# A change to a kernel

A Trainium2 kernel in raw Bass. Each change is traced through the code before it is run; then its result is given, and at the end why.

## The inputs

The reference program's inputs, by name, type and shape:

~~~text
x: float32 [1250, 1024]
src: int32 [20000]
dst: int32 [20000]
L0_gnn_ln_in_g: float32 [1024]
L0_gnn_ln_in_b: float32 [1024]
L0_gnn_W1: float32 [1024, 512]
L0_gnn_b1: float32 [512]
L0_gnn_W2: float32 [512, 256]
L0_gnn_b2: float32 [256]
L0_gnn_layer_Wa: float32 [3, 256, 256]
L0_gnn_layer_ba: float32 [3, 256]
L0_gnn_layer_Wb: float32 [3, 256, 256]
L0_gnn_layer_bb: float32 [3, 256]
L0_gnn_layer_ng: float32 [3, 256]
L0_gnn_layer_nb: float32 [3, 256]
L0_gnn_Wd1: float32 [256, 512]
L0_gnn_bd1: float32 [512]
L0_gnn_Wd2: float32 [512, 1024]
L0_gnn_bd2: float32 [1024]
L0_gnn_out_g: float32 [1024]
L0_gnn_out_b: float32 [1024]
L1_gnn_W_self0: float32 [1024, 1024]
L1_gnn_W_neigh0: float32 [1024, 1024]
L1_gnn_b0: float32 [1024]
L1_gnn_W_self1: float32 [1024, 1024]
L1_gnn_W_neigh1: float32 [1024, 1024]
L1_gnn_b1: float32 [1024]
~~~

## The kernel

This version passes the check below. Parts that the changes do not touch are left out, as marked.

~~~python
import concourse.bass as bass
from concourse import mybir
ALU = mybir.AluOpType
ACT = mybir.ActivationFunctionType
AX = mybir.AxisListType
F32 = mybir.dt.float32
F32R = mybir.dt.float32r
BF16 = mybir.dt.bfloat16
F16 = mybir.dt.float16
I32 = mybir.dt.int32
N, E = 1250, 20000
D, H, B, LAYERS = 1024, 512, 256, 3
NT = 125
T = N // NT
EC = 125
C = E // EC
PAIRS = T // 2
KD, KH, KB = D // 128, H // 128, B // 128
CH = 418
NCH = -(-N // CH)
NW = CH * NCH
EPS = 1e-5
HALVES = ((0, 0), (0, 1), (1, 0))
EXACT_COUNTS = 2 ** 12
EP = 80
DW = 50
WINDOWS = N // DW
KEYS = DW * T
GROUP = 2 * NT // DW
STATIC = 7
VISITS = STATIC + 1
# ... lines 32 to 34 left out
class Map:
    def __init__(self, nc, start):
        self.nc, self.at = nc, start
    def __call__(self, name, shape, dt):
        size = 2 if dt in (BF16, F16) else 4
        for n in shape[1:]:
            size *= n
        t = self.nc.alloc_sbuf_tensor_at(name, list(shape), dt, offset=self.at)
        self.at += -(-size // 32) * 32
        return t
def newton_rstd(dve, done, count, rstd, var_eps, root, scratch):
    dve.reciprocal(rstd, root).then_inc(done, 1)
    dve.wait_ge(done, count + 1)
    dve.tensor_tensor(scratch, rstd, rstd, ALU.mult).then_inc(done, 1)
    dve.wait_ge(done, count + 2)
    dve.tensor_tensor(scratch, scratch, var_eps, ALU.mult).then_inc(done, 1)
    dve.wait_ge(done, count + 3)
    dve.tensor_scalar(scratch, scratch, -0.5, 1.5, ALU.mult, ALU.add).then_inc(done, 1)
    dve.wait_ge(done, count + 4)
    dve.tensor_tensor(rstd, rstd, scratch, ALU.mult).then_inc(done, 1)
    dve.wait_ge(done, count + 5)
# ... lines 56 to 73 left out
def graph_block(nc, block, sem, io, s):
    RING, HT, NE = 12, T // 2, NT + 1
    dst_in, src_in, table_in, visit_in, consts_in = (sem("dst_in"), sem("src_in"), sem("table_in"),
        sem("visit_in"), sem("consts_in"))
    x_in = [sem("x_in0"), sem("x_in1")]
    w_in, w_hi, w_ready = [sem("gw_in0"), sem("gw_in1")], sem("gw_hi"), sem("gw_ready")
# ... lines 80 to 85 left out
    hot_ready, hot_free = sem("hot_ready"), sem("hot_free")
    more_visit, more_picked, more_picks, more_tab, more_ready, more_free = (sem("more_visit"), sem("more_picked"),
        sem("more_picks"), sem("more_tab"), sem("more_ready"), sem("more_free"))
    counts_out = sem("counts_out")
    stat_step, var_ready, root_ready, norm_step, norm_ready = (sem("stat_step"), sem("var_ready"), sem("root_ready"),
        sem("norm_step"), sem("norm_ready"))
    xhat_ready, xhat_read, xt_affine, xt_hi, xt_split = (sem("xhat_ready"), sem("xhat_read"), sem("xt_affine"),
        sem("xt_hi"), sem("xt_split"))
    z1_mm, z1_relu, z1_hi, z1_split = sem("z1_mm"), sem("z1_relu"), sem("z1_hi"), sem("z1_split")
    at_stored, eye_added = [sem("at_stored0"), sem("at_stored1")], sem("eye_added")
    padded, places_set = sem("padded"), sem("places_set")
    at = Map(nc, s.work_at)
# ... lines 98 to 100 left out
    hot_keys = at("hot_keys", [128, RING, KEYS], BF16)
    hot_src = at("hot_src", [128, RING, 128], BF16)
    z1_f32 = at("z1_f32", [128, KH, 2 * NE], F32)
    assert at.at <= s.ring_at, at.at - s.ring_at
    at = Map(nc, s.ring_at + 8192)
    more_keys = at("more_keys", [128, GROUP, KEYS], BF16)
    more_src = at("more_src", [128, GROUP, 128], BF16)
    offsets = at("offsets", [128, 2, WINDOWS, VISITS], F32)
    assert at.at <= s.stage_at
    at = Map(nc, s.stage_at)
# ... lines 111 to 113 left out
    tab = at("tab", [128, 2, WINDOWS, VISITS], F32)
# ... lines 115 to 121 left out
    var_eps, root, rstd, shift, scratch = [at(n, [128, 2], F32) for n in ("var_eps", "root", "rstd", "shift", "scratch")]
    trips_i = at("trips_i", [128, PAIRS], I32)
    iota = at("iota", [128, KEYS], F16)
    assert at.at <= nc.sbuf_usable_end, at.at - nc.sbuf_usable_end
    at = Map(nc, s.wide_at)
    w_f32 = [at(f"w_f32_{n}", [128, 1024], F32) for n in range(KD // 2 + 1)]
# ... lines 128 to 134 left out
    cols = at("range_cols", [128, 2], F32)
# ... lines 136 to 138 left out
    assert at.at <= s.wide_at + 8 * NW * KH
    ps_counts, ps_x, ps_z1 = s.banks[0:GROUP], s.banks[5:7], [s.banks[b] for b in (7, 5, 6, 7)]
    def node_cols(p, n=2):
        return slice(2 * p * NT, 2 * p * NT + n * NT)
    def rows_slot(p, u):
        return 1 if u else 2 * (p % 2)
    def tile_halves(p):
# ... lines 146 to 151 stand in the diff
        sp.dma_start(src_i[0:EP, :, :].rearrange("p j e -> p (j e)"), io["src_chunks"]).then_inc(src_in, 16)
        sp.dma_start(visit_ids[0:1, :, :].rearrange("p g v -> p (g v)"), io["visit_ids"]).then_inc(visit_in, 16)
        sp.dma_start(iota[:, :], io["iota"]).then_inc(visit_in, 16)
# ... lines 155 to 161 left out
        def load_rows(p):
            for u in range(2):
                sp.wait_ge(xhat_ready, 2 * p + u - 1)
                t = 2 * p + u
                sp.dma_start(x_rows[u][:, :], io["x"][t * NT:t * NT + 128, :]).then_inc(x_in[u], 16)
        load_rows(1)
        for p in range(PAIRS):
            if p + 2 < PAIRS:
                load_rows(p + 2)
            sp.wait_ge(counts_out, 2 * GROUP * (p + 1))
            if p >= 2:
# ... lines 173 to 178 stand in the diff
        def take_root(p):
            act.wait_ge(var_ready, p + 1)
            act.activation(root[0:NT, :], var_eps[0:NT, :], ACT.Sqrt).then_inc(root_ready, 1)
        def normalize(p, u):
            t = 2 * p + u
            act.wait_ge(norm_ready, p + 1)
            act.wait_ge(x_in[u], 16 * (p + 1))
            if p > 0:
                act.wait_ge(xhat_read, t - 1)
            act.activation(xhat[u][0:NT, :], x_rows[u][0:NT, :], ACT.Identity, bias=shift[0:NT, u:u + 1],
                           scale=rstd[0:NT, u:u + 1]).then_inc(xhat_ready, 1)
        def affine(p, u):
# ... lines 191 to 194 left out
            for k in range(KD):
                act.activation(xt_f32[:, k, :], ps_x[k // 4][:, (k % 4) * NT:(k % 4 + 1) * NT], ACT.Identity,
                               bias=s.ln_gb[:, 1, k:k + 1], scale=s.ln_gb[:, 0, k:k + 1]).then_inc(xt_affine, 1)
# ... lines 198 to 301 left out
    def _(dve):
# ... lines 303 to 306 left out
        def statistics(p):
# ... lines 308 to 314 left out
            dve.tensor_scalar(var_eps[0:NT, :], mean_var[0:NT, :, 1], EPS, None, ALU.add).then_inc(var_ready, 1)
        def normalizer(p):
            dve.wait_ge(var_ready, p + 1)
            dve.wait_ge(root_ready, p + 1)
            newton_rstd(dve, norm_step, 5 * p, rstd[0:NT, :], var_eps[0:NT, :], root[0:NT, :], scratch[0:NT, :])
# ... lines 320 to 330 stand in the diff
            with dve.Fori(first_trip, last_trip) as trip:
                dve.tensor_scalar(visits[0:EP, own], visits[0:EP, own], 1.0, None, ALU.add).then_inc(more_visit, 1)
                dve.wait_ge(more_visit, trip)
                dve.tensor_scalar(more_pick[0:EP, 0, :], visits[0:EP, own], chunk_ids[0:EP, 0:1], None, ALU.is_equal)
                dve.tensor_scalar(more_pick[0:EP, 1, :], visits[0:EP, own], chunk_ids[0:EP, 1:2], None, ALU.is_equal)\
# ... lines 336 to 432 left out
        for p in range(PAIRS):
            for j in range(GROUP):
# ... lines 435 to 443 left out
                if p == 0:
# ... lines 445 to 448 left out
                    if j == 3:
# ... lines 450 to 455 stand in the diff
            for j in range(GROUP):
                visit(n, GROUP * p + j, STATIC - 1)
                n += 1
            if p + 2 < PAIRS:
# ... lines 460 to 468 left out
    def _(pe):
        def turn_norm(p, u):
            t = 2 * p + u
            pe.wait_ge(xhat_ready, t + 1)
            if t > 0:
                pe.wait_ge(xt_affine, KD * t)
            if p + u > 1:
                pe.wait_ge(z1_relu, KH * (p + u - 1) - 1)
            for k in range(KD):
                mm = pe.transpose(ps_x[k // 4][:, (k % 4) * NT:(k % 4 + 1) * NT],
# ... lines 479 to 487 stand in the diff
            for q in range(2):
                for j in range(2):
                    mm = pe.matmul(out[0:EC, q * width:(q + 1) * width], keys[q][0:EP, j, :], chosen(j),
                                   start=(j == 0), stop=(j == 1))
            return mm
        def more(p, first_trip, last_trip):
            with pe.Fori(first_trip, last_trip) as trip:
# ... lines 495 to 499 left out
                for j in range(GROUP):
                    mm = pe.matmul(ps_counts[j][:, 0:KEYS], more_src[0:EC, j, :], more_keys[0:EC, j, :],
                                   start=False, stop=False)
                mm.then_inc(more_free, 1)
        def dense(p):
# ... lines 505 to 507 left out
            own = slice(p % 2, p % 2 + 2)
# ... lines 509 to 560 left out
def encoder_block(nc, block, sem, io, s):
    w_in, w_hi, w_ready, w_free = sem("w_in"), sem("w_hi"), sem("w_ready"), sem("w_free")
    wd_in = [sem(f"wd_in{k}") for k in range(3)]
    wd_hi, wd_ready = sem("wd_hi"), sem("wd_ready")
# ... lines 565 to 567 left out
    z_mm, z_out, z_hi, z_split = sem("z_mm"), sem("z_out"), sem("z_hi"), sem("z_split")
    g_mm, g_hi, g_lo = sem("g_mm"), sem("g_hi"), sem("g_lo")
    b_mm, b_added, b_step, b_root, b_norm = (sem("b_mm"), sem("b_added"), sem("b_step"), sem("b_root"),
        sem("b_norm"))
    b_stats, b_var = sem("b_stats"), sem("b_var")
    t_mm, t_out, h_added, h_hi, h_ready = sem("t_mm"), sem("t_out"), sem("h_added"), sem("h_hi"), sem("h_ready")
    x_copied, x_summed = sem("x_copied"), sem("x_summed")
    at = Map(nc, s.stage_at)
    w_f32 = at("w_f32", [128, 1024], F32)
# ... lines 577 to 583 left out
    deg_parts = nc.alloc_sbuf_tensor_at("deg_parts", [128, T, NT], F32, offset=at.at)
    degrees = nc.alloc_sbuf_tensor_at("degrees", [128, NT], F32, offset=at.at + 4 * T * 128)
    zb = at("zb", [128, T, B], F32)
    assert at.at <= nc.sbuf_usable_end, at.at - nc.sbuf_usable_end
    at = Map(nc, s.work_at)
    ht = at("ht", [128, 2, KB, NW], F32R)
    zt = at("zt", [128, 2, KB, NW], F32R)
    gn = at("gn", [128, 2, T, B], F32R)
# ... lines 592 to 597 stand in the diff
    UNITS = UNIT_B1 + LAYERS - 1
    SLOT = [0, 1, 0, 1, 0]
    FREED = [0, 0, 1, 2, 3]
    ZC = KB * NCH
    TILES = [0] + [min(T, (c + 1) * CH // NT) for c in range(NCH)]
    GROUPS = list(zip(TILES, TILES[1:]))
    ROOTS = len(GROUPS)
    assert GROUPS == [(0, 3), (3, 6), (6, 10)]
# ... lines 606 to 709 left out
        def roots(i, group):
            lo, hi = GROUPS[group]
            act.wait_ge(b_var, ROOTS * i + group + 1)
            act.activation(b_rt[0:NT, lo:hi], b_ve[0:NT, lo:hi], ACT.Sqrt).then_inc(b_root, 1)
# ... lines 714 to 797 left out
        def normalize(i, group):
            lo, hi = GROUPS[group]
            dve.wait_ge(b_var, ROOTS * i + group + 1)
            dve.wait_ge(b_root, ROOTS * i + group + 1)
            newton_rstd(dve, b_step, (T + 5 * ROOTS) * i + hi + 5 * group, b_rs[0:NT, lo:hi], b_ve[0:NT, lo:hi],
                        b_rt[0:NT, lo:hi], b_scr[0:NT, lo:hi])
            for t in range(lo, hi):
                dve.tensor_scalar(zb[0:NT, t, :], zb[0:NT, t, :], b_mv[0:NT, t, 0:1], b_rs[0:NT, t:t + 1],
                                  ALU.subtract, ALU.mult).then_inc(b_norm, 1)
# ... lines 807 to 871 left out
    def _(pe):
# ... lines 873 to 913 left out
        def turn(i, lo, hi):
            for t in range(lo, hi):
                pe.wait_ge(b_norm, T * i + t + 1)
                if t >= 2:
                    pe.wait_ge(t_out, KB * (T * i + t - 1))
                for k in range(KB):
                    mm = pe.transpose(ps_t[t % 2][:, k * NT:(k + 1) * NT], zb[0:NT, t, k * 128:(k + 1) * 128],
                                      s.ident[0:NT, 0:NT])
                mm.then_inc(t_mm, 1)
# ... lines 923 to 932 left out
        def layer(i, last):
# ... lines 934 to 947 left out
            if last:
                last_dense(0)
                turn(i, 6, T)
                for c in range(1, NCH):
# ... lines 952 to 954 left out
            turn(i, 6, T)
            next_g(i, 6, T)
# ... lines 957 to 965 stand in the diff
                       lambda h, k: s.wide[:, h, k, cols], KH)
            mm.then_inc(z_mm, 1)
        pe.wait_ge(z_mm, ZC)
        pe.sem_inc(w_free, 1)
        pe.wait_ge(deg_summed, 1)
        pe.transpose(ps_t[1][0:NT, 0:T], degrees[0:T, :], s.ident[0:T, 0:T]).then_inc(deg_turned, 1)
        pe.wait_ge(w_ready, UNIT_WA + 1)
# ... lines 973 to 985 left out
def decoder_block(nc, block, sem, io, s):
    x_in, y_in, row_in = s.dx_in, s.dy_in, s.row_in
    y_mm, y_added, z1_ready, z2_ready = sem("y_mm"), sem("y_added"), sem("z1_ready"), sem("z2_ready")
    mean_ready, sq_ready = [[sem(f"dec_{n}{j}") for j in range(2)] for n in ("mean_ready", "sq_ready")]
    root_ready, rstd_step = sem("dec_root_ready"), sem("dec_rstd_step")
    const_set, shift_ready, x2_ready = sem("const_set"), sem("shift_ready"), sem("x2_ready")
# ... lines 992 to 999 stand in the diff
    z_sum = [at(f"z_sum{u}", [128, 1], F32) for u in range(2)]
    minus_mean = [[at(f"dec_minus_mean{j}{u}", [128, 1], F32) for u in range(2)] for j in range(2)]
# ... lines 1002 to 1014 stand in the diff
            sp.wait_ge(z1_ready, t - 1)
            sp.wait_ge(sq_ready[0], t - 1)
            sp.dma_start(y[t % 2][:, :], io["x_bd"][t * NT:t * NT + 128, :]).then_inc(y_in[t % 2], 16)
        def load_x(t):
            if t >= 3:
                sp.wait_ge(z2_ready, t - 2)
            sp.dma_start(xo[t % 3][:, :], io["x_ob"][t * NT:t * NT + 128, :]).then_inc(x_in[t % 3], 16)
# ... lines 1022 to 1027 stand in the diff
            if t >= 3:
                store(t - 3)
        for layer in range(2):
            sp.dma_start(s.sage_bias[:, layer, :], io["sage_b"][layer:layer + 1, :].to_broadcast([128, D]))\
              .then_inc(s.bias_in, 16)
        for t in range(T - 3, T):
            store(t)
# ... lines 1035 to 1040 stand in the diff
            pool.memset(x2[u][:, :], 0.0).then_inc(const_set, 1)
        for u in range(2):
            pool.dma_start(w_f32[u][:, :], io["w_neigh"][0, 0, u]).then_inc(wn_in[u], 16)
        for k in range(KD):
            u = k % 2
            pool.wait_ge(z2_ready, k + 1)
            pool.wait_ge(wn_in[u], 16 * (k // 2) + 16)
            hi, lo = [s.w_neigh[:, h, k * 512:(k + 1) * 512] for h in range(2)]
            pool.tensor_copy(hi, w_f32[u][:, :]).then_inc(wn_hi, 1)
            pool.wait_ge(wn_hi, k + 1)
            pool.tensor_tensor(lo, w_f32[u][:, :], raw(hi), ALU.subtract).then_inc(wn_ready, 1)
# ... lines 1052 to 1173 stand in the diff
                          s.rows[u][0:NT, k * 128:(k + 1) * 128], s.ident[0:NT, 0:NT])
    mm.then_inc(s.turned, 1)
def sage_block(nc, block, sem, io, s):
    rows_in, bias_in, rows, b_rows = s.rows_in, s.bias_in, s.rows, s.sage_bias
    turned, ht_ready, st_hi, st_ready, h_used = (s.turned, sem("ht_ready"), sem("st_hi"),
        sem("st_ready"), sem("h_used"))
# ... lines 1180 to 1184 left out
    res_in = [sem("res_in0"), sem("res_in1")]
    w_in, w_hi, w_ready = [sem("sw_in0"), sem("sw_in1")], sem("sw_hi"), sem("sw_ready")
# ... lines 1187 to 1195 stand in the diff
    res = [at(f"res{u}", [128, 2, 512], F32) for u in range(2)]
    f_st = at("f_st", [128, 2, 6], F32)
# ... lines 1198 to 1205 stand in the diff
    def counted(phase):
        return T * phase, T * ((phase + 1) // 2), T * (phase // 2)
    @block.sync
    def _(sp):
        for landed, count in s.x2_landed:
            sp.wait_ge(landed, count)
        def load_rows(i, u):
            sp.wait_ge(o_out[u], 16 * (HF + 2) + 16 * i)
            sp.dma_start(rows[u][:, :], io["h1_dram"][bass.ds(2 * i + u, 1), :, :].rearrange("a p d -> (a p) d"))\
              .then_inc(rows_in[u], 16)
        def load_counts(phase, i, u):
# ... lines 1217 to 1222 left out
            if l == 1:
                if hf == 0:
                    sp.wait_ge(o_out[u], 16 * (T + 1) + 16 * i)
                else:
                    sp.wait_ge(o_out[u], 16 * (T + 1) + 16 * HF)
                    sp.wait_ge(f_normed, 2 * t + 2)
                sp.dma_start(res[u][:, 0, :], io["x2_dram"][bass.ds(t, 1), :, 512 * hf:512 * hf + 512]
                             .rearrange("a p d -> (a p) d")).then_inc(res_in[u], 16)
# ... lines 1231 to 1236 stand in the diff
                    for u in range(2):
                        sp.wait_ge(turned, 2 * i + u - 1)
                        load_rows(i, u)
            if agg:
                with sp.Fori(0, HF - 1) as i:
# ... lines 1242 to 1245 left out
                        load_rows(0, u)
                for u in range(2):
# ... lines 1248 to 1253 stand in the diff
            if phase == 0:
                continue
            w = io["w_self" if agg else "w_neigh"]
            to = s.w_self if agg else s.w_neigh
            for u in range(2):
                pool.dma_start(w_f32[u][:, :], w[l, hf, u]).then_inc(w_in[u], 16)
            if phase >= 2:
                pool.wait_ge(h_used, T * (phase - 1) + 2)
            for k in range(KD):
# ... lines 1263 to 1266 left out
                pool.tensor_copy(hi, w_f32[u][:, :]).then_inc(w_hi, 1)
                pool.wait_ge(w_hi, c + 1)
                pool.tensor_tensor(lo, w_f32[u][:, :], raw(hi), ALU.subtract).then_inc(w_ready, 1)
                pool.wait_ge(w_ready, c + 1)
# ... lines 1271 to 1280 stand in the diff
        for u in range(2):
            if phase + 1 < len(PHASES):
                stage(phase + 1, 0, u)
            tile(phase, HF - 1, u)
    @block.scalar
    def _(act):
        def stage(phase, i, u):
            n0, g0, o0 = counted(phase)
            t = 2 * i + u
            cols = bass.ds(t * NT, NT)
            if phase == 4:
                act.wait_ge(turned, t + 1)
                carry_waits(act, s.carried)
                for b in range(2):
                    act.activation(ht[:, 4 * b:4 * b + 4, cols],
                                   ps_t[b][:, 0:4 * NT].rearrange("p (k n) -> p k n", k=4), ACT.Copy)\
                       .then_inc(ht_ready, 1)
                act.wait_ge(ht_ready, 2 * t + 3)
            act.wait_ge(h_used, n0 + t + 1)
            carry_waits(act, s.carried)
            act.activation(st[u][:, 0, :, :], ht[:, :, cols], ACT.Copy).then_inc(st_hi, 1)
        def tile(phase, i, u):
            l, hf, agg = PHASES[phase]
            n0, g0, o0 = counted(phase)
            t = 2 * i + u
            whole = bass.ds(t, 1)
            if not agg:
                act.wait_ge(h_used, n0 + t + 3)
                carry_waits(act, s.carried)
                act.activation(g[0:NT, 0, bass.ds(t, 1), :].rearrange("p a n -> p (a n)"), ps_g[u][0:NT, :],
                               ACT.Copy).then_inc(g_hi, 1)
            elif l == 0:
                act.wait_ge(o_done, o0 + t + 3)
                act.activation(o[u][0:NT, :], o[u][0:NT, :], ACT.Relu).then_inc(o_relu, 1)
                act.wait_ge(o_relu, o0 + t + 1)
                act.dma_start(io["h1_dram"][whole, :, 512 * hf:512 * hf + 512].rearrange("a p d -> (a p) d"), o[u][:, :])\
                   .then_inc(o_out[u], 16)
            elif hf == 0:
                act.wait_ge(o_done, o0 + t + 3)
                act.dma_start(io["y_dram"][whole, :, :].rearrange("a p d -> (a p) d"), o[u][:, :]).then_inc(o_out[u], 16)
            else:
                act.wait_ge(f_var, t + 1)
                act.activation(f_rt[0:NT, :], f_ve[0:NT, :], ACT.Sqrt).then_inc(f_root, 1)
                act.wait_ge(f_norm, t + 1)
                for h, y in enumerate((res[u][0:NT, 1, :], o[u][0:NT, :])):
                    act.activation(rows[u][0:NT, 512 * h:512 * h + 512], y, ACT.Identity, bias=f_sh[u][0:NT, :],
                                   scale=f_rs[u][0:NT, :]).then_inc(f_normed, 1)
# ... lines 1328 to 1339 stand in the diff
    @block.vector
    def _(dve):
        def stage(phase, i, u):
            n0, g0, o0 = counted(phase)
            t = 2 * i + u
            dve.wait_ge(st_hi, n0 + t + 1)
            dve.tensor_tensor(st[u][:, 1, :, :], ht[:, :, bass.ds(t * NT, NT)], raw(st[u][:, 0, :, :]),
                              ALU.subtract).then_inc(st_ready, 1)
        def tile(phase, i, u):
# ... lines 1349 to 1367 left out
            dve.scalar_tensor_tensor(out=o[u][0:NT, :], in0=ps_a[u][0:NT, :], scalar=s.deg_inv[0:NT, bass.ds(t, 1)],
                                     in1=o[u][0:NT, :], op0=ALU.mult, op1=ALU.add).then_inc(o_done, 1)
            if l == 1 and hf == 1:
# ... lines 1371 to 1374 left out
                dve.wait_ge(f_root, t + 1)
                newton_rstd(dve, f_step, 8 * t + 3, f_rs[u][0:NT, :], f_ve[0:NT, :], f_rt[0:NT, :], f_sc[0:NT, :])
# ... lines 1377 to 1385 stand in the diff
        def turn(i, u):
            t = 2 * i + u
            pe.wait_ge(rows_in[u], 16 * i + 16)
            pe.wait_ge(ht_ready, 2 * t + 1)
            turn_rows(pe, s, u)
        def product(out, u, w):
            for k in range(KD):
                for p, (a, b) in enumerate(HALVES):
                    mm = pe.matmul(out, st[u][:, a, k, :], w[:, b, k * 512:(k + 1) * 512],
                                   start=(k == 0 and p == 0), stop=(k == KD - 1 and p == 2))
            return mm
        def tile(phase, i, u):
            l, hf, agg = PHASES[phase]
            n0, g0, o0 = counted(phase)
            t = 2 * i + u
            pe.wait_ge(st_ready, n0 + t + 1)
            if not agg:
                pe.wait_ge(g_lo, g0 + t + 1)
                product(ps_g[u][0:NT, :], u, s.w_neigh).then_inc(h_used, 1)
                return
            pe.wait_ge(o_done, o0 + t + 1)
            product(ps_self[u][0:NT, :], u, s.w_self).then_inc(h_used, 1)
            pe.wait_ge(g_lo, g0 + 2)
            pe.wait_ge(a_in[u], 16 * (HF * (o0 // T) + i) + 16)
            def products(cast):
                for k in range(T):
                    for h in range(2):
                        mm = pe.matmul(ps_a[u][0:NT, :], cast(a_st[u][0:NT, k, :]), cast(g[0:NT, h, k, :]),
                                       start=(k == 0 and h == 0), stop=(k == T - 1 and h == 1))
                mm.then_inc(o_mm, 1)
# ... lines 1416 to 1422 stand in the diff
                        turn(i + 1, u)
            for u in range(2):
# ... lines 1425 to 1432 stand in the diff
                pe.wait_ge(w_ready, KD * phase)
# ... lines 1434 to 1436 left out
def places(nc):
    s = Places()
    at = Map(nc, -(-nc.sbuf_base // 32) * 32)
    s.ident = at("ident", [128, 128], F32)
# ... lines 1441 to 1446 left out
    s.wide = at("wide", [128, 2, KH, NW], F32R)
    s.at_at = at.at
    s.at_ = at("a_turned", [128, T, NW], F32R)
    s.work_at = at.at
    at.at += 2 * KD * NW * 4
# ... lines 1452 to 1455 left out
    at = Map(nc, s.g_at + 2 * T * 512 * 4)
    s.w_self = at("w_self", [128, 2, KD * 512], F32R)
    s.w_neigh = at("w_neigh", [128, 2, KD * 512], F32R)
# ... lines 1459 to 1470 stand in the diff
    s.dy_in = [nc.alloc_semaphore(f"dy_in{u}") for u in range(2)]
    s.row_in = nc.alloc_semaphore("row_in")
    s.rows_in = [nc.alloc_semaphore(f"rows_in{u}") for u in range(2)]
    s.bias_in = nc.alloc_semaphore("bias_in")
    s.turned = nc.alloc_semaphore("turned")
    s.carried = nc.alloc_semaphore("carried")
    s.banks = [nc.alloc_psum_tensor(f"bank{b}", [128, 512], F32) for b in range(8)]
    return s
def layout(inputs):
# ... lines 1480 to 1482 left out
    def cols(v):
# ... lines 1484 to 1494 left out
    out = {
# ... lines 1496 to 1507 left out
        "w_units": np.concatenate([
# ... lines 1509 to 1511 left out
            + [pair(g["layer_Wb"][i], g["layer_Wa"][i + 1] if i + 1 < LAYERS else empty) for i in range(1, LAYERS)]),
# ... lines 1513 to 1517 left out
        "ln_gb": np.stack([cols(g["ln_in_g"]), cols(g["ln_in_b"])], 1),
    }
# ... lines 1520 to 1527 stand in the diff
    import numpy as np
# ... lines 1529 to 1531 left out
    io = {name: nc.dram_tensor(name, a.shape, mybir.dt.from_np(a.dtype), kind="ExternalInput").ap()
          for name, a in arrays.items()}
    for name, shape in (("at_dram", (T, 128, T, NT)), ("x2_dram", (T, 128, D)), ("h1_dram", (T, 128, D)),
                        ("x_bd", (N + 128 - NT, D)), ("x_ob", (N + 128 - NT, D)),
                        ("y_dram", (T, 128, 512))):
        io[name] = nc.dram_tensor(name, shape, F32, kind="Internal").ap()
    io["out"] = nc.dram_tensor("out", (N, D), F32, kind="ExternalOutput").ap()
# ... lines 1539 to 1541 left out
~~~

## The check

Each version is built for the chip and then run in the instruction-level simulator with its race detector on. The run must end, and the outputs must be finite and agree with the reference within bounds. A version can fail by a data race, a semaphore race, a deadlock, NaN or inf, wrong values, a read of memory that it has not written, or a refusal by the build. The simulator fills memory that was never written with NaN and refuses most reads of bytes that still belong to an earlier tile.

## Change 1, to the kernel above

~~~diff
--- before.py
+++ after.py
@@ -146,6 +146,13 @@
         return [(0, 2 * p), (1, 2 * p + 1)] if p % 2 == 0 else [(1, 2 * p), (0, 2 * p + 1)]
     def window_visits(p):
         return slice(p * GROUP, (p + 1) * GROUP)
+    def visit_place(p, i):
+        n = GROUP * STATIC * p + i
+        if p > 0 and i < GROUP:
+            return more_src, more_keys, i, n - GROUP + 1
+        in_ring = [m for m in range(n + 1) if m < GROUP * STATIC or m % (GROUP * STATIC) >= GROUP]
+        r = len(in_ring) - 1
+        return hot_src, hot_keys, r % RING, in_ring[r - RING] + 1 if r >= RING else 0
     @block.sync
     def _(sp):
         sp.dma_start(dst_i[0:EP, :, :].rearrange("p j e -> p (j e)"), io["dst_chunks"]).then_inc(dst_in, 16)
@@ -173,6 +180,9 @@
                 sp.wait_ge(eye_added, 2 * (p - 1))
             for t in (2 * p, 2 * p + 1):
                 sp.dma_start(io["at_dram"][t, :, :, :], raw(s.at_[:, :, t * NT:(t + 1) * NT])).then_inc(at_stored[p % 2], 16)
+        s.rows_normed, s.turns_read = (xhat_ready, 2 * PAIRS), (xhat_read, 2 * PAIRS)
+        s.counts_read, s.dense_read = (counts_out, 2 * GROUP * PAIRS), (z1_relu, KH * PAIRS)
+        s.z1_filled, s.wide_padded, s.w2_split = z1_split, (padded, 3), (w_ready, KD // 2 + 1)
         s.at_landed = [(at_stored[u], 32 * ((PAIRS + 1 - u) // 2)) for u in range(2)]
     @block.scalar
     def _(act):
@@ -320,11 +330,11 @@
             dve.scalar_tensor_tensor(out=shift[0:NT, :], in0=mean_var[0:NT, :, 0], scalar=-1.0, in1=rstd[0:NT, :],
                                      op0=ALU.mult, op1=ALU.mult).then_inc(norm_ready, 1)
         def visit(n, g, v):
-            slot = n % RING
-            if n >= RING:
-                dve.wait_ge(hot_free, n - RING + 1)
-            dve.tensor_scalar(hot_src[0:EC, slot, 0:NT], iota[0:EC, 0:NT], tab[0:EC, 1, g, v:v + 1], None, ALU.is_equal)
-            dve.tensor_scalar(hot_keys[0:EC, slot, :], iota[0:EC, :], tab[0:EC, 0, g, v:v + 1], None, ALU.is_equal)\
+            place_src, place_keys, slot, freed = visit_place(n // (GROUP * STATIC), n % (GROUP * STATIC))
+            if freed:
+                dve.wait_ge(hot_free, freed)
+            dve.tensor_scalar(place_src[0:EC, slot, 0:NT], iota[0:EC, 0:NT], tab[0:EC, 1, g, v:v + 1], None, ALU.is_equal)
+            dve.tensor_scalar(place_keys[0:EC, slot, :], iota[0:EC, :], tab[0:EC, 0, g, v:v + 1], None, ALU.is_equal)\
                .then_inc(hot_ready, 1)
         def more(p, first_trip, last_trip):
             own = window_visits(p)
@@ -450,6 +460,8 @@
                         normalizer(1)
             if p == 0:
                 dve.wait_ge(trips_known, PAIRS + 1)
+            if p > 0:
+                dve.wait_ge(hot_free, GROUP * STATIC * p + GROUP)
             last_trip = dve.value_load(trips_i[0:1, p:p + 1], min_val=p + 2, max_val=(C - STATIC) * (p + 1) + 1)
             more(p, first_trip, last_trip)
             first_trip = last_trip
@@ -479,9 +491,9 @@
                                   xhat[u][0:NT, k * 128:(k + 1) * 128], s.ident[0:NT, 0:NT])
             mm.then_inc(xhat_read, 1)
         def count(n, j, start, stop):
-            slot = n % RING
+            place_src, place_keys, slot, _ = visit_place(n // (GROUP * STATIC), n % (GROUP * STATIC))
             pe.wait_ge(hot_ready, n + 1)
-            mm = pe.matmul(ps_counts[j][:, 0:KEYS], hot_src[0:EC, slot, :], hot_keys[0:EC, slot, :],
+            mm = pe.matmul(ps_counts[j][:, 0:KEYS], place_src[0:EC, slot, :], place_keys[0:EC, slot, :],
                            start=start, stop=stop)
             mm.then_inc(hot_free, 1)
         def choose(out, width, chosen):
@@ -592,6 +604,10 @@
     h_f32 = at("h_f32", [128, KB, NW], F32)
     wd_f32 = [at(f"wd_f32_{u}", [128, D], F32) for u in range(2)] + [w_f32]
     assert at.at <= s.ring_at, at.at - s.ring_at
+    s.h_split, s.z1_products, s.z1_split = (h_ready, T * LAYERS), (z_mm, KB * NCH * (LAYERS + 1) + KH * NCH), z_split
+    s.z1_relued = (z_out, KB * NCH * (LAYERS + 1) + KH * NCH)
+    s.wd_split, s.z1_chunks = wd_ready, 2 + KB * NCH * (LAYERS + 1)
+    s.rows_turned, s.sums_free = (t_out, KB * T * LAYERS), (b_norm, T * LAYERS)
     ps_z, ps_g, ps_t = s.banks[0:2], s.banks[2:6], s.banks[6:8]
     B2, BA, NG, NB, BD = KH, KH + KB, KH + KB + KB * LAYERS, KH + KB + 2 * KB * LAYERS, KH + KB + 3 * KB * LAYERS
     UNIT_W2, UNIT_WA, UNIT_B0, UNIT_WD1, UNIT_B1 = range(5)
@@ -957,9 +973,14 @@
             pe.wait_ge(g_mm, T * i + 2 * T)
             pe.sem_inc(w_free, 1)
         w2 = s.wring[:, 0, :, :].rearrange("p h (k m) -> p h k m", k=KH)
-        pe.wait_ge(w_ready, UNIT_W2 + 1)
+        pe.wait_ge(*s.w2_split)
+        pe.wait_ge(*s.counts_read)
         for j in range(ZC):
             m, cols = chunk(j)
+            if m == 0:
+                pe.wait_ge(s.z1_filled, min(PAIRS, -(-cols.stop // (2 * NT))))
+            if cols.stop > N:
+                pe.wait_ge(*s.wide_padded)
             if j >= 2:
                 pe.wait_ge(z_out, j - 1)
             mm = dense(ps_z[j % 2][:, 0:CH], lambda h, k: w2[:, h, k, m * 128:(m + 1) * 128],
@@ -992,8 +1013,8 @@
     x2_turned, ht_filled = sem("x2_turned"), sem("ht_filled")
     x2_out = [sem("x2_out0"), sem("x2_out1")]
     wn_in, wn_hi, wn_ready = [sem("wn_in0"), sem("wn_in1")], sem("wn_hi"), sem("wn_ready")
-    at = Map(nc, s.dec_at)
-    w_f32 = [at(f"wn_f32_{u}", [128, 512], F32) for u in range(2)]
+    at = Map(nc, s.dec_small_at)
+    w_f32 = s.wn_f32
     squares = at("squares", [128, D], BF16)
     eps = at("eps", [128, 1], F32)
     y_sum = [at(f"y_sum{u}", [128, 2], F32) for u in range(2)]
@@ -1002,13 +1023,11 @@
     shift = [at(f"dec_shift{u}", [128, 1], F32) for u in range(2)]
     square_sum, var_eps, root, rstd, scratch = [[at(f"dec_{n}{u}", [128, 2], F32) for u in range(2)]
         for n in ("square_sum", "var_eps", "root", "rstd", "scratch")]
-    assert at.at <= s.row_at, at.at - s.row_at
-    at = Map(nc, s.row_at + 5 * 4 * D)
-    xo = s.xo + [at("dec_x2", [128, D], F32)]
-    y, z = s.xy, [at(f"dec_z{u}", [128, D], F32) for u in range(2)]
-    assert at.at <= s.ht_at, at.at - s.ht_at
+    assert at.at <= s.dec_small_at + 3456, at.at - s.dec_small_at
+    xo, y, z = s.xo, s.xy, s.dec_z
     gain_row = s.gain_row
     x2, banks, ht = s.rows, s.banks, s.ht
+    y_banks = [banks[2:4], banks[0:2]]
     @block.sync
     def _(sp):
         def load_y(t):
@@ -1022,6 +1041,7 @@
         def store(t):
             sp.wait_ge(x2_ready, t + 3)
             sp.dma_start(io["x2_dram"][t, :, :], x2[t % 2][:, :]).then_inc(x2_out[t % 2], 16)
+        sp.wait_ge(*s.h_split)
         for t in range(2, T):
             load_x(t)
             load_y(t)
@@ -1035,6 +1055,7 @@
         s.x2_landed = [(x2_out[u], 16 * (T // 2 + 1)) for u in range(2)]
     @block.gpsimd
     def _(pool):
+        pool.wait_ge(*s.z1_products)
         pool.memset(eps[:, :], EPS).then_inc(const_set, 1)
         pool.memset(square_sum[0][:, :], 1.0).then_inc(const_set, 1)
         for u in range(2):
@@ -1052,122 +1073,128 @@
             if k + 2 < KD:
                 pool.wait_ge(wn_ready, k + 1)
                 pool.dma_start(w_f32[u][:, :], io["w_neigh"][0, 0, k + 2]).then_inc(wn_in[u], 16)
+    def deviations(act, t, j):
+        u, own = t % 2, (t + j) % 2
+        act.wait_ge(mean_ready[j], t + 1)
+        act.wait_ge(sq_ready[1 - j], t + j)
+        act.activation(squares[0:NT, :], (z if j else y)[u][0:NT, :], ACT.Square,
+                       bias=minus_mean[j][u][0:NT, :], accum_out=square_sum[own][0:NT, j:j + 1])\
+           .then_inc(sq_ready[j], 1)
+    def roots(act, t):
+        act.wait_ge(sq_ready[0], min(t + 1, T))
+        act.wait_ge(sq_ready[1], t)
+        act.activation(root[t % 2][0:NT, :], square_sum[t % 2][0:NT, :], ACT.Sqrt, bias=eps[0:NT, :],
+                       scale=1.0 / D).then_inc(root_ready, 1)
+    def normalize(act, t):
+        u = t % 2
+        act.wait_ge(shift_ready, t + 1)
+        act.wait_ge(x2_out[u], 16 * (t // 2) + 16)
+        act.wait_ge(x2_turned, t + 1)
+        act.activation(x2[u][0:NT, :], z[u][0:NT, :], ACT.Identity, bias=shift[u][0:NT, :],
+                       scale=rstd[(t + 1) % 2][0:NT, 1:2]).then_inc(x2_ready, 1)
+    def fill(act, t):
+        act.wait_ge(x2_turned, t + 3)
+        for b in range(2):
+            act.activation(ht[:, 4 * b:4 * b + 4, t * NT:(t + 1) * NT],
+                           banks[4 + 2 * (t % 2) + b][:, 0:4 * NT].rearrange("p (k n) -> p k n", k=4), ACT.Copy)\
+               .then_inc(ht_filled, 1)
+    s.deviations, s.roots, s.normalize, s.fill = deviations, roots, normalize, fill
+    s.ht_filled, s.x2_done, s.y_products, s.y_read = ht_filled, (x2_ready, T + 2), (y_mm, T), y_added
     @block.scalar
     def _(act):
-        def deviations(t, j):
-            u, own = t % 2, (t + j) % 2
-            act.wait_ge(mean_ready[j], t + 1)
-            act.wait_ge(sq_ready[1 - j], t + j)
-            act.activation(squares[0:NT, :], (z if j else y)[u][0:NT, :], ACT.Square,
-                           bias=minus_mean[j][u][0:NT, :], accum_out=square_sum[own][0:NT, j:j + 1])\
-               .then_inc(sq_ready[j], 1)
-        def roots(t):
-            act.wait_ge(sq_ready[0], min(t + 1, T))
-            act.wait_ge(sq_ready[1], t)
-            act.activation(root[t % 2][0:NT, :], square_sum[t % 2][0:NT, :], ACT.Sqrt, bias=eps[0:NT, :],
-                           scale=1.0 / D).then_inc(root_ready, 1)
-        def normalize(t):
-            u = t % 2
-            act.wait_ge(shift_ready, t + 1)
-            act.wait_ge(x2_out[u], 16 * (t // 2) + 16)
-            act.wait_ge(x2_turned, t + 1)
-            act.activation(x2[u][0:NT, :], z[u][0:NT, :], ACT.Identity, bias=shift[u][0:NT, :],
-                           scale=rstd[(t + 1) % 2][0:NT, 1:2]).then_inc(x2_ready, 1)
-        def fill(t):
-            act.wait_ge(x2_turned, t + 3)
-            for b in range(2):
-                act.activation(ht[:, 4 * b:4 * b + 4, t * NT:(t + 1) * NT],
-                               banks[4 + 2 * (t % 2) + b][:, 0:4 * NT].rearrange("p (k n) -> p k n", k=4), ACT.Copy)\
-                   .then_inc(ht_filled, 1)
         for u in range(2):
             act.sem_inc(x2_out[u], 16)
         act.sem_inc(x2_turned, 2)
         act.wait_ge(const_set, 4)
-        for t in range(T):
+        for t in range(T - 1):
             if t >= 2:
-                fill(t - 2)
-            deviations(t, 0)
-            roots(t)
+                fill(act, t - 2)
+            deviations(act, t, 0)
+            roots(act, t)
             if t >= 1:
-                normalize(t - 1)
-            deviations(t, 1)
-        roots(T)
-        fill(T - 2)
-        normalize(T - 1)
-        fill(T - 1)
+                normalize(act, t - 1)
+            deviations(act, t, 1)
+        fill(act, T - 3)
+    def rstds(dve, t):
+        u = t % 2
+        ve, rs, sc = var_eps[u][0:NT, :], rstd[u][0:NT, :], scratch[u][0:NT, :]
+        dve.wait_ge(sq_ready[0], min(t + 1, T))
+        dve.wait_ge(sq_ready[1], t)
+        dve.tensor_scalar(ve, square_sum[u][0:NT, :], 1.0 / D, EPS, ALU.mult, ALU.add).then_inc(rstd_step, 1)
+        dve.wait_ge(root_ready, t + 1)
+        newton_rstd(dve, rstd_step, 6 * t + 1, rs, ve, root[u][0:NT, :], sc)
+    def second_shift(dve, t):
+        u = t % 2
+        dve.tensor_tensor(shift[u][0:NT, :], minus_mean[1][u][0:NT, :], rstd[(t + 1) % 2][0:NT, 1:2], ALU.mult)\
+           .then_inc(shift_ready, 1)
+    def tile(dve, t):
+        u = t % 2
+        dve.wait_ge(y_mm, t + 1)
+        dve.wait_ge(y_in[u], 16 * (t // 2) + 16)
+        for c in range(2):
+            cols = slice(512 * c, 512 * c + 512)
+            dve.scalar_tensor_tensor(out=y[u][0:NT, cols], in0=y_banks[u][c][0:NT, :], scalar=1.0,
+                                     in1=y[u][0:NT, cols], op0=ALU.mult, op1=ALU.add,
+                                     accum_out=y_sum[u][0:NT, c:c + 1]).then_inc(y_added, 1)
+        dve.wait_ge(y_added, 2 * t + 2)
+        dve.tensor_scalar(minus_mean[0][u][0:NT, :], y_sum[u][0:NT, 0:1], y_sum[u][0:NT, 1:2], -1.0 / D,
+                          ALU.add, ALU.mult).then_inc(mean_ready[0], 1)
+        dve.wait_ge(mean_ready[0], t + 1)
+        dve.wait_ge(x2_ready, t + 1)
+        dve.scalar_tensor_tensor(out=z[u][0:NT, :], in0=y[u][0:NT, :], scalar=minus_mean[0][u][0:NT, :],
+                                 in1=gain_row[0:NT, :], op0=ALU.add, op1=ALU.mult).then_inc(z1_ready, 1)
+        rstds(dve, t)
+        if t >= 1:
+            second_shift(dve, t - 1)
+        dve.wait_ge(z1_ready, t + 1)
+        dve.wait_ge(x_in[t % 3], 16 * (t // 3) + 16)
+        dve.scalar_tensor_tensor(out=z[u][0:NT, :], in0=z[u][0:NT, :], scalar=rstd[u][0:NT, 0:1],
+                                 in1=xo[t % 3][0:NT, :], op0=ALU.mult, op1=ALU.add,
+                                 accum_out=z_sum[u][0:NT, :]).then_inc(z2_ready, 1)
+        dve.wait_ge(z2_ready, t + 1)
+        dve.tensor_scalar(minus_mean[1][u][0:NT, :], z_sum[u][0:NT, :], -1.0 / D, None, ALU.mult)\
+           .then_inc(mean_ready[1], 1)
+    def last_rows(dve):
+        tile(dve, T - 1)
+        rstds(dve, T)
+        second_shift(dve, T - 1)
+    s.last_rows = last_rows
     @block.vector
     def _(dve):
-        def rstds(t):
-            u = t % 2
-            ve, rs, sc = var_eps[u][0:NT, :], rstd[u][0:NT, :], scratch[u][0:NT, :]
-            dve.wait_ge(sq_ready[0], min(t + 1, T))
-            dve.wait_ge(sq_ready[1], t)
-            dve.tensor_scalar(ve, square_sum[u][0:NT, :], 1.0 / D, EPS, ALU.mult, ALU.add).then_inc(rstd_step, 1)
-            dve.wait_ge(root_ready, t + 1)
-            newton_rstd(dve, rstd_step, 6 * t + 1, rs, ve, root[u][0:NT, :], sc)
-        def second_shift(t):
-            u = t % 2
-            dve.tensor_tensor(shift[u][0:NT, :], minus_mean[1][u][0:NT, :], rstd[(t + 1) % 2][0:NT, 1:2], ALU.mult)\
-               .then_inc(shift_ready, 1)
-        def tile(t):
-            u = t % 2
-            dve.wait_ge(y_mm, t + 1)
-            dve.wait_ge(y_in[u], 16 * (t // 2) + 16)
-            for c in range(2):
-                cols = slice(512 * c, 512 * c + 512)
-                dve.scalar_tensor_tensor(out=y[u][0:NT, cols], in0=banks[2 * u + c][0:NT, :], scalar=1.0,
-                                         in1=y[u][0:NT, cols], op0=ALU.mult, op1=ALU.add,
-                                         accum_out=y_sum[u][0:NT, c:c + 1]).then_inc(y_added, 1)
-            dve.wait_ge(y_added, 2 * t + 2)
-            dve.tensor_scalar(minus_mean[0][u][0:NT, :], y_sum[u][0:NT, 0:1], y_sum[u][0:NT, 1:2], -1.0 / D,
-                              ALU.add, ALU.mult).then_inc(mean_ready[0], 1)
-            dve.wait_ge(mean_ready[0], t + 1)
-            dve.wait_ge(x2_ready, t + 1)
-            dve.scalar_tensor_tensor(out=z[u][0:NT, :], in0=y[u][0:NT, :], scalar=minus_mean[0][u][0:NT, :],
-                                     in1=gain_row[0:NT, :], op0=ALU.add, op1=ALU.mult).then_inc(z1_ready, 1)
-            rstds(t)
-            if t >= 1:
-                second_shift(t - 1)
-            dve.wait_ge(z1_ready, t + 1)
-            dve.wait_ge(x_in[t % 3], 16 * (t // 3) + 16)
-            dve.scalar_tensor_tensor(out=z[u][0:NT, :], in0=z[u][0:NT, :], scalar=rstd[u][0:NT, 0:1],
-                                     in1=xo[t % 3][0:NT, :], op0=ALU.mult, op1=ALU.add,
-                                     accum_out=z_sum[u][0:NT, :]).then_inc(z2_ready, 1)
-            dve.wait_ge(z2_ready, t + 1)
-            dve.tensor_scalar(minus_mean[1][u][0:NT, :], z_sum[u][0:NT, :], -1.0 / D, None, ALU.mult)\
-               .then_inc(mean_ready[1], 1)
         dve.sem_inc(x2_ready, 2)
         dve.wait_ge(row_in, 16)
-        for t in range(T):
-            tile(t)
-        rstds(T)
-        second_shift(T - 1)
+        for t in range(T - 1):
+            tile(dve, t)
+    def turn(pe, t):
+        pe.wait_ge(x2_ready, t + 3)
+        if t >= 2:
+            pe.wait_ge(ht_filled, 2 * (t - 1))
+        for k in range(KD):
+            mm = pe.transpose(banks[4 + 2 * (t % 2) + k // 4][:, (k % 4) * NT:(k % 4 + 1) * NT],
+                              x2[t % 2][0:NT, k * 128:(k + 1) * 128], s.ident[0:NT, 0:NT])
+        mm.then_inc(x2_turned, 1)
+    s.turn_x2 = turn
     @block.tensor
     def _(pe):
         def product(t):
             if t >= 2:
                 pe.wait_ge(y_added, 2 * (t - 1))
+            pe.wait_ge(s.z1_split, s.z1_chunks + KH * (((t + 1) * NT - 1) // CH + 1))
+            if t == 1:
+                pe.wait_ge(*s.z1_relued)
             for c in range(2):
                 for k in range(KH):
+                    if t == c == 0:
+                        pe.wait_ge(s.wd_split, k + 1)
                     for p, (a, b) in enumerate(HALVES):
-                        mm = pe.matmul(banks[2 * (t % 2) + c][0:NT, :], s.wide[:, a, k, t * NT:(t + 1) * NT],
+                        mm = pe.matmul(y_banks[t % 2][c][0:NT, :], s.wide[:, a, k, t * NT:(t + 1) * NT],
                                        s.w_self[:, b, k * D + 512 * c:k * D + 512 * c + 512],
                                        start=(k == 0 and p == 0), stop=(k == KH - 1 and p == 2))
             mm.then_inc(y_mm, 1)
-        def turn(t):
-            pe.wait_ge(x2_ready, t + 3)
-            if t >= 2:
-                pe.wait_ge(ht_filled, 2 * (t - 1))
-            for k in range(KD):
-                mm = pe.transpose(banks[4 + 2 * (t % 2) + k // 4][:, (k % 4) * NT:(k % 4 + 1) * NT],
-                                  x2[t % 2][0:NT, k * 128:(k + 1) * 128], s.ident[0:NT, 0:NT])
-            mm.then_inc(x2_turned, 1)
         for t in range(T):
             product(t)
             if t >= 2:
-                turn(t - 2)
-        for t in range(T - 2, T):
-            turn(t)
+                turn(pe, t - 2)
 def turn_rows(pe, s, u):
     for k in range(KD):
         mm = pe.transpose(s.banks[4 + k // 4][:, (k % 4) * NT:(k % 4 + 1) * NT],
@@ -1187,9 +1214,9 @@
     o_set = sem("o_set")
     f_step, f_var, f_root, f_norm, f_normed = sem("f_step"), sem("f_var"), sem("f_root"), sem("f_norm"), sem("f_normed")
     g = nc.alloc_sbuf_tensor_at("g_rows", [128, 2, T, 512], F32R, offset=s.g_at)
-    at = Map(nc, s.dec_at)
     ht = s.ht
-    st = [at(f"h_stage{u}", [128, 2, KD, NT], F32R) for u in range(2)]
+    st = [nc.alloc_sbuf_tensor_at(f"h_stage{u}", [128, 2, KD, NT], F32R, offset=s.st_at[u]) for u in range(2)]
+    at = Map(nc, s.dec_small_at)
     a_st = [at(f"a_stage{u}", [128, T, NT], F32R) for u in range(2)]
     w_f32 = [at(f"w_stage{u}", [128, 512], F32) for u in range(2)]
     o = [at(f"o{u}", [128, 512], F32) for u in range(2)]
@@ -1198,8 +1225,8 @@
     f_mv = at("f_mv", [128, 2], F32)
     f_ve, f_rt, f_sc = [at(f"f_{n}", [128, 1], F32) for n in ("ve", "rt", "sc")]
     f_rs, f_sh = [[at(f"f_{n}{u}", [128, 1], F32) for u in range(2)] for n in ("rs", "sh")]
-    assert at.at <= s.ht_at, at.at - s.ht_at
-    ps_g, ps_self, ps_t, ps_a = s.banks[0:2], s.banks[2:4], s.banks[4:6], s.banks[6:8]
+    assert at.at <= s.st_at[1], at.at - s.st_at[1]
+    ps_g, ps_self, ps_t, ps_a = s.banks[2:4], s.banks[0:2], s.banks[4:6], s.banks[6:8]
     HF = T // 2
     OUT_ROWS = ((0, 120), (120, NT))
     PHASES = [(l, hf, agg) for l in range(2) for hf in range(2) for agg in range(2)]
@@ -1231,6 +1258,7 @@
                 if hf == 1:
                     sp.dma_start(res[u][:, 1, :], io["y_dram"][bass.ds(t, 1), :, :].rearrange("a p d -> (a p) d"))\
                       .then_inc(res_in[u], 16)
+        sp.wait_ge(*s.x2_done)
         for phase, (l, hf, agg) in enumerate(PHASES):
             if phase == 4:
                 with sp.Fori(1, HF) as i:
@@ -1248,6 +1276,7 @@
                     load_counts(phase, HF - 1, u)
     @block.gpsimd
     def _(pool):
+        pool.wait_ge(*s.x2_done)
         for u in range(2):
             pool.memset(o[u][:, :], 0.0).then_inc(o_set, 1)
         for phase, (l, hf, agg) in enumerate(PHASES):
@@ -1271,10 +1300,7 @@
                 if k + 2 < KD:
                     pool.dma_start(w_f32[u][:, :], w[l, hf, k + 2]).then_inc(w_in[u], 16)
     def through(eng, phase, stage, tile):
-        if phase == 0:
-            for u in range(2):
-                stage(phase, 0, u)
-        with eng.Fori(0, HF - 1) as i:
+        with eng.Fori(1 if phase == 0 else 0, HF - 1) as i:
             for u in range(2):
                 stage(phase, i + 1, u)
                 tile(phase, i, u)
@@ -1328,12 +1354,30 @@
                 act.wait_ge(f_normed, 2 * t + 6)
                 for p0, p1 in OUT_ROWS:
                     act.dma_start(io["out"][bass.ds(t * NT + p0, p1 - p0), :], rows[u][p0:p1, :]).then_inc(o_out[u], 16)
-        act.wait_ge(bias_in, 32)
         for u in range(2):
             act.sem_inc(o_out[u], 16)
         act.sem_inc(ht_ready, 1)
         act.sem_inc(f_normed, 4)
+        act.sem_inc(h_used, 2)
+        act.wait_ge(s.ht_filled, 4)
+        for u in range(2):
+            stage(0, 0, u)
+        s.deviations(act, T - 1, 0)
+        s.roots(act, T - 1)
+        s.normalize(act, T - 2)
+        s.deviations(act, T - 1, 1)
+        s.roots(act, T)
+        s.fill(act, T - 2)
+        stage(0, 1, 0)
+        tile(0, 0, 0)
+        s.normalize(act, T - 1)
+        stage(0, 1, 1)
+        s.fill(act, T - 1)
+        tile(0, 0, 1)
+        act.wait_ge(s.ht_filled, 2 * T)
         for phase in range(len(PHASES)):
+            if phase == 1:
+                act.wait_ge(bias_in, 32)
             through(act, phase, stage, tile)
         for u in range(2):
             act.wait_ge(o_out[u], 16 * (5 * HF + 1))
@@ -1377,9 +1421,16 @@
                 norm_shift(dve, f_sh[u][0:NT, :], f_mv[0:NT, :], f_rs[u][0:NT, :], f_norm)
         dve.sem_inc(g_lo, 2)
         dve.sem_inc(o_done, 2)
-        dve.wait_ge(bias_in, 32)
-        dve.wait_ge(o_set, 2)
+        for u in range(2):
+            stage(0, 0, u)
+        s.last_rows(dve)
+        for u in range(2):
+            stage(0, 1, u)
+            tile(0, 0, u)
         for phase in range(len(PHASES)):
+            if phase == 1:
+                dve.wait_ge(bias_in, 32)
+                dve.wait_ge(o_set, 2)
             through(dve, phase, stage, tile)
     @block.tensor
     def _(pe):
@@ -1416,7 +1467,7 @@
             exact_counts(pe, max_degree, products)
         def products(phase):
             first_of_layer, last_of_layer = phase == 4, phase == 3
-            with pe.Fori(0, HF - 1) as i:
+            with pe.Fori(1 if phase == 0 else 0, HF - 1) as i:
                 for u in range(2):
                     tile(phase, i, u)
                     if first_of_layer:
@@ -1425,8 +1476,11 @@
                 tile(phase, HF - 1, u)
                 if last_of_layer:
                     turn(0, u)
-        pe.sem_inc(h_used, 2)
         pe.sem_inc(o_mm, 2)
+        pe.wait_ge(s.y_read, 2 * (T - 1))
+        for u in range(2):
+            tile(0, 0, u)
+            s.turn_x2(pe, T - 2 + u)
         max_degree = pe.value_load(s.max_degree[0:1, 0:1], min_val=0, max_val=E)
         for phase in range(len(PHASES)):
             if phase > 0:
@@ -1459,12 +1513,17 @@
     s.rows = [at(f"h_rows{u}", [128, D], F32) for u in range(2)]
     s.sage_bias = at("sage_bias", [128, 2, D], F32)
     s.dec_at = at.at
-    s.row_at = s.work_at + 4 * KB * NW * 4
-    at = Map(nc, s.row_at)
+    s.wn_f32 = [at(f"wn_f32_{u}", [128, 512], F32) for u in range(2)]
+    dec_x1 = at("dec_x1", [128, D], F32)
+    s.dec_small_at = at.at
+    at.at += 3456
     s.gain_row = at("gain_row", [128, D], F32)
     s.xy = [at(f"dec_y{u}", [128, D], F32) for u in range(2)]
-    s.xo = [at(f"dec_x{u}", [128, D], F32) for u in range(2)]
-    s.ht_at = at.at + 3 * 4 * D + 8192
+    s.xo = [at("dec_x0", [128, D], F32), dec_x1, at("dec_x2", [128, D], F32)]
+    s.dec_z = [at(f"dec_z{u}", [128, D], F32) for u in range(2)]
+    s.st_at = [s.dec_at, at.at]
+    s.ht_at = at.at + 2 * KD * NT * 4
+    assert s.dec_small_at - s.dec_at >= 2 * KD * NT * 4
     s.ht = nc.alloc_sbuf_tensor_at("h_turned", [128, KD, N], F32, offset=s.ht_at)
     assert s.ht_at + 4 * KD * N <= nc.sbuf_usable_end
     s.dx_in = [nc.alloc_semaphore(f"dx_in{u}") for u in range(3)]
@@ -1520,8 +1579,8 @@
     return {name: np.ascontiguousarray(v) for name, v in out.items()}
 def program(nc, io):
     s = places(nc)
-    for stage in (graph_block, encoder_block, decoder_block, sage_block):
-        with nc.Block() as block:
+    with nc.Block() as block:
+        for stage in (graph_block, encoder_block, decoder_block, sage_block):
             stage(nc, block, nc.alloc_semaphore, io, s)
 def kernel(**inputs):
     import concourse.bacc as bacc
~~~

### Trace

1. The hunks in order.
- `visit_place`: for p>0, visits i<GROUP go to `more_src`/`more_keys`; the rest use the ring of 12.
- Graph sp: exports (semaphore, count) pairs on `s`.
- DVE `visit`, PE `count`: use `visit_place`; DVE adds a `hot_free` wait before `more`.
- Encoder: exports pairs; PE adds waits on `w2_split`, `counts_read`, `z1_filled`, `wide_padded`.
- Decoder: small tiles move to `dec_small_at`; `y_banks = [banks[2:4], banks[0:2]]`; sp waits `h_split`; pool waits `z1_products`; tile T-1 and turns T-2, T-1 move into sage; PE `product` gains waits.
- Sage: `st` at `st_at`, the rest at `dec_small_at`; `ps_g` and `ps_self` swap banks; sp and pool wait `x2_done`; phase 0 trip 0 is peeled; `sem_inc(h_used, 2)` moves from PE to ACT.
- `places`: new layout.
- `program`: the four `nc.Block()` become one, so every boundary between stages goes.

2. Constants: T=10, PAIRS=5, GROUP=5, STATIC=7, 35 visits per pair, KB=2, KH=4, KD=8, NCH=3, ZC=6.

3. `visit_place`. p=0: n=0..34 are all in the ring; n=12 takes slot 0 with freed=1, as before. p=1, i=0: n=35, `more` slot 0, freed=31, so the matmul of visit 30 is done. n=40: r=35, slot 11, `in_ring[23]+1`=24, and visit 23 was the last user of slot 11. p=4, last visit n=174: r=154, slot 10, previous user `in_ring[142]`. The ring counts are consistent.

4. Do static visits and the `more` loop collide on `more_src`? In the loop, `more(p)` comes before the last five visits (`STATIC - 1`). On PE, the count of visit 30 follows the `more` matmuls if PE mirrors that order. The Trainium skill, "TensorE: Matmul & The Clock Gate", states that matmuls start and end in program order, so freed=31 covers them. In the other direction, `wait_ge(hot_free, 35p+5)` covers the matmuls of visits 35..39 before `more(1)` writes. Columns 125:128 of `more_src` are read by the matmul; their writer is in left-out lines.

5. Boundary graph to encoder, PE. `w2_split` = (`w_ready`, 5) fits the five `w_f32_n`. `counts_read` = 50 equals `2*GROUP*(p+1)` at p=4, and frees banks 0-4 before `ps_z` (banks 0-1). `z1_filled` for chunks stopping at 418, 836, 1254 gives 2, 4, min(5,6)=5. These close.

6. Boundary graph to encoder, other engines. The encoder allocates `w_f32` at `s.stage_at`, over graph's `x_rows`, and `ht`, `zt`, `gn` at `s.work_at`, over `w1`, `xt` and `xt_f32`. The diff adds no wait to the encoder's sp, act, dve or pool streams. `rows_normed`, `turns_read`, `dense_read`, `rows_turned`, `sums_free` are set in this diff and used in no printed line; being new names, they cannot be used in unchanged lines either. Graph's pool stream needs no late event in any printed line; whether an encoder load into `stage_at` could meet a late read of graph's tiles there stays open. Sp's last graph wait is `counts_out` 50, which does follow all visits. The encoder's loads are left out, so this exposure cannot be followed to its end.

7. Boundary encoder to decoder, DVE. `dve.wait_ge(row_in, 16)` precedes reads of `gain_row`. `s.xy`, `s.xo`, `gain_row` now sit after `dec_at`, no longer at `work_at + 4*KB*NW*4`. The early loads of tiles 0 and 1 into them are issued from left-out encoder lines whose waits were written for the old addresses; whether they cover the new ones is not printed. `load_x(2)` has no wait of its own and depends on `h_split` (`h_ready`, 30), while it reads `x_ob` in DRAM, whose store is left out.

8. Decoder pool. It waits `z1_products` = 6*4+12=36 on `z_mm`, the end of PE's z products. It then runs `pool.memset(x2[u], 0.0)` on `s.rows` and DMAs into `wn_f32` at `dec_at`. ACT or DVE readers of encoder tensors in those bytes would be ordered through `z_mm`. The `w_neigh` writes wait `z2_ready` k+1 as before.

9. Decoder PE banks. Tile 0 uses banks 2-3 (encoder `ps_g`), tile 1 banks 0-1 (`ps_z`) behind `z1_relued`. For tile 0 the waits are `z1_split` 26+4=30 and `wd_split`; `sums_free` is not waited on. `turn(pe, 0)` writes banks 4-5 and `turn(pe, 1)` banks 6-7 (`ps_t`), with `rows_turned` not waited on. Both come long after the last layer through chains in left-out lines.

10. Sage ACT, first instructions. The decoder ACT stream ends with `deviations(8,1)`, `fill(7)`. Then `wait_ge(ht_filled, 4)` and `stage(0,0,u)`, which waits `h_used` ≥ 1, 2, met by the `sem_inc`. `st[0]` sits at `dec_at`: 2*8*125*4 = 8000 bytes over `wn_f32` (bytes 0-4095) and `dec_x1` (4096-8191).

11. Is `dec_x1` free? `xo[1]` serves t=1, 4, 7. DVE reads it in tile 7 (`z2_ready` 8), before `mean_ready[1]` 8, which ACT waited on in `deviations(7,1)`. Tile 9 uses `xo[0]`. Closed by that wait.

12. Is `wn_f32` free? Pool at k=7 waits `z2_ready` ≥ 8 and `wn_in[1]` ≥ 64, then runs `tensor_copy(hi, w_f32[1])` and `tensor_tensor(lo, w_f32[1], raw(hi), subtract)`, which increments `wn_ready` to 8. At k=6 it reads `w_f32[0]`, and issues no later wait on `wn_ready` 7 since k+2<KD fails. ACT's stage write of `st[0][:, 0]` covers bytes 0-3999, that is all of `w_f32[0]` and most of `w_f32[1]`. ACT's waits up to there are `mean_ready`, `sq_ready`, `shift_ready`, `x2_out`, `x2_turned`, `ht_filled`, `h_used`, `const_set`. `const_set` comes from pool's memsets, before any of these reads; none of the others passes through `wn_hi` or `wn_ready`. The Block boundary was what separated the two. The write and pool's reads at k=6, 7 are unordered.

13. The consumer side of the same gap. PE `tile(0,0,0)` reads `s.w_neigh` in `product`, after `y_read` 18, `st_ready` 1 and `g_lo` 1. The only weight wait is `pe.wait_ge(w_ready, KD*phase)` under `if phase > 0`. No printed line waits on `wn_ready` on PE, so pool's writes of `hi` and `lo` are unordered against these matmuls as well.

14. Remaining places. `a_st`, `w_f32`, `o` overlay `eps`, `y_sum`, `gain_row`, `xy`; sp and pool wait `x2_ready` 12, the last `normalize`, which follows DVE's last shift. PE `y_read` 18 frees banks 2-3 from tile 8. `ps_g[1]` is bank 3, also tile 8's. Order of the peeled part: ACT `normalize(8)` needs `x2_turned` 9, met by turn 6; `fill(8)` needs 11, from `turn_x2(8)` after `tile(0,0,0)`, which needs only DVE `stage(0,0,0)`. `tile(0,0,0)` on ACT needs `h_used` 3, given by that product. No cycle appears. The `h_used` increments by PE follow ACT's `sem_inc` through `st_hi` and `st_ready`.

15. Weighing. Steps 12 and 13 show memory accesses with no semaphore chain between them on any schedule: ACT's write of `st[0]` against pool's reads of `wn_f32`, and PE's reads of `w_neigh` against pool's writes. Steps 6, 7 and 9 leave earlier exposures open, of the same kind, whose deciding lines are left out. No deadlock or illegal operand was found in the printed lines. The forecast is a data race, reported at the latest at the start of the sage stage.

Verdict before the run: it fails with a data race (chance of passing: 7 in 100).

### Result

The version failed with a data race.

~~~text
RaceCondition: Single-core race (core 0)
WRITE(h_stage0_6261) without proper synchronization with prior op READ(wn_f32_0_63) which is Pool instruction #143, but this WRITE is only synchronized with Pool instructions through #121.
Prior Instruction I-5504 :  PL TensorTensor wait:S[wn_hi]>=7 out=[dt.float32r@w_neigh_59_set+7168:[[8192, 128], [1, 512]]] in=[dt.float32@wn_f32_0_63_set:[[512, 128], [1, 512]], dt.float32@w_neigh_59_set+3072:[[8192, 128], [1, 512]]] op=AluOpType.subtract  update:S[wn_ready]++1
Current Instruction I-6863 : ACT Activation out=[dt.float32r@h_stage0_6261_set:[[2000, 128], [1, 1000]]] in=[dt.float32@h_turned_73_set:[[10000, 128], [1250, 8], [1, 125]], 0, 1, 0] func=ActivationFunctionType.Copy  update:S[st_hi]++1
~~~

## Trying a fix

Step 12 found this fault: Prior I-5504 is Pool's k=6 subtract, reading `w_f32[0]` after `wn_hi` 7; Current I-6863 is ACT's `stage(0, 0, 0)`. ACT must wait for `wn_ready` 8. That wait also closes step 13, through `st_hi` and `st_ready` to PE.

~~~diff
--- before.py
+++ after.py
@@ -1101,4 +1101,5 @@
     s.deviations, s.roots, s.normalize, s.fill = deviations, roots, normalize, fill
     s.ht_filled, s.x2_done, s.y_products, s.y_read = ht_filled, (x2_ready, T + 2), (y_mm, T), y_added
+    s.wn_split = wn_ready, KD
     @block.scalar
     def _(act):
@@ -1361,4 +1362,5 @@
         act.sem_inc(h_used, 2)
         act.wait_ge(s.ht_filled, 4)
+        act.wait_ge(*s.wn_split)
         for u in range(2):
             stage(0, 0, u)
~~~

`wn_ready` reaches 8 only after both last Pool subtractions, so the write of `h_stage0` follows every read of `wn_f32`, and PE's first product follows the writes of `w_neigh`. Pool at k=7 needs `z2_ready` 8, from DVE's tile 7, which ACT has already served, so no cycle arises. No space changes. The remaining risk is another missing order later in the sage stage, hidden by this stop. A pass is likelier than not. Chance of passing: 77 in 100.

The patched version passed the check.

The run confirms that the wait for `wn_ready` 8 closes the reported race and that no later one hid behind it; the patched version was not run on a chip. The patch cures the fault. It gives up the overlap of ACT's first `stage` calls with Pool's last weight split, which the shared bytes of `st[0]` require, while `stage(0, 0, 1)` writes other bytes and is held back too.

## Why change 1 failed

The deciding rule comes from the Trainium skill, "Trainium Architecture — The Big Picture": engines run in parallel and are ordered only by semaphores. The overlay at `dec_at` also stood in the passing kernel, where the decoder and sage stages had separate `nc.Block()`s; the change merged them.

A chip would be harmed too whenever Pool lags, because `w_neigh` would be computed from overwritten bytes.

The trace in hindsight. The forecast was right, and step 12 decided it.

Step 6 is false in "Sp's last graph wait is `counts_out` 50": `sp.wait_ge(eye_added, 2 * (p - 1))`, value 6 at p=4, follows it.

Step 13's second fault is real in the failing version. The patched version does not have it, although PE gains no wait of its own.

Steps 4, 6, 7, 8 and 9 rested partly on left-out lines. The patched version adds no wait there and the checker reports nothing, which settles those doubts for the simulator only.

To carry over. When separate `nc.Block()` stages are merged, take each tensor of the later stage that shares any bytes with a tensor of the earlier one, whether or not the two start at the same offset, and each tensor that the earlier stage fills for the later one. Check that the later stage's writes are ordered, directly or through a chain of semaphores, after the earlier reads and writes of the same bytes, and its reads after the writes that fill them. Count every engine and every DMA, including a side stream such as Pool's weight split.
